# A change to a kernel

A Trainium2 kernel in raw Bass. Each change is traced through the code before it is run; then its result is given, and at the end why.

## The inputs

The reference program's inputs, by name, type and shape:

~~~text
x: float32 [128, 128, 128]
adj: float32 [128, 128, 128]
nodemask: float32 [128, 128]
L0_gnn_W1: float32 [5, 128, 256]
L0_gnn_b1: float32 [5, 256]
L0_gnn_W2: float32 [5, 256, 128]
L0_gnn_b2: float32 [5, 128]
L0_gnn_fusion_w: float32 [5]
L0_ffn_Wg: float32 [8, 128]
L0_ffn_bg: float32 [8]
L0_ffn_W1: float32 [8, 512, 128]
L0_ffn_b1: float32 [8, 512]
L0_ffn_W2: float32 [8, 128, 512]
L0_ffn_b2: float32 [8, 128]
L1_gnn_W: float32 [128, 128]
L1_gnn_b: float32 [128]
L1_ffn_sW1: float32 [128, 128]
L1_ffn_sb1: float32 [128]
L1_ffn_sW2: float32 [128, 128]
L1_ffn_sb2: float32 [128]
L1_ffn_sW3: float32 [128, 128]
L1_ffn_sb3: float32 [128]
L1_ffn_eW1: float32 [4, 128, 128]
L1_ffn_eb1: float32 [4, 128]
L1_ffn_eW2: float32 [4, 128, 64]
L1_ffn_eb2: float32 [4, 64]
L1_ffn_eW3: float32 [4, 64, 128]
L1_ffn_eb3: float32 [4, 128]
L1_ffn_gW: float32 [128, 4]
L1_ffn_gb: float32 [4]
~~~

## The kernel

This version passes the check below. Parts that the changes do not touch are left out, as marked.

~~~python
import numpy as np
import concourse.bass as bass
from concourse import mybir
from contextlib import ExitStack
F32 = mybir.dt.float32
F16 = mybir.dt.float16
F32R = mybir.dt.float32r
I32 = mybir.dt.int32
ALU = mybir.AluOpType
ACT = mybir.ActivationFunctionType
AX = mybir.AxisListType
P = 128
B = 128
N = P
D = P
R = 4
# ... lines 17 to 19 left out
GN = [len(g) for g in GROUPS]
GPT = [P // n for n in GN]
GB = [-(-(-(-B // k)) // R) for k in GPT]
GOFF = [sum(GN[:g]) for g in range(len(GROUPS))]
GR = sum(GN)
NGB = sum(GB)
GHID = 256
# ... lines 27 to 38 left out
def consts():
    i = np.arange(P)
    ident = np.eye(P, dtype=np.float32)
    sel = np.zeros((GR, P), np.float32)
    for g, nodes in enumerate(GROUPS):
        for n, node in enumerate(nodes):
            sel[GOFF[g] + n, node] = 1
    before = (i[:, None] < i[None, :]).astype(np.float32)
    b8 = (np.arange(E0)[None, :] < np.arange(E0)[:, None]).astype(np.float32)
    cf = np.concatenate([
        ident,
        np.broadcast_to(np.arange(E0, 0, -1, dtype=np.float32), (P, E0)),
        np.broadcast_to(b8.reshape(1, -1), (P, E0 * E0)),
        np.broadcast_to(np.arange(P, dtype=np.float32), (P, P)),
# ... lines 53 to 57 left out
        np.broadcast_to(np.arange(P, dtype=np.float32), (P, P)),
# ... lines 59 to 64 left out
    return cf, ch, sel, selp
# ... lines 66 to 69 left out
def build(nc, x_tok, x_grp, a_grp, w_grp, fus, wg, bg, w_exp, a_t, w_gcn, b_gcn, mask_t,
# ... lines 71 to 76 left out
    with top:
        def alloc(ctx, name, shape, dt=F32):
            return ctx.enter_context(nc.sbuf_tensor(name, shape, dt))
        def bank(ctx, name, shape, dt=F32):
            return ctx.enter_context(nc.psum_tensor(name, shape, dt))
        def sem(name):
            return top.enter_context(nc.semaphore(name))
        def pair(name):
            return [sem(name + "_even"), sem(name + "_odd")]
        def turns(eng, n, body):
            body(0, 0, True, False)
            body(0, 1, True, True)
            with eng.Fori(2, n - 1, 2) as i:
                body(i, 0, True, True)
                body(i, 1, True, True)
            body(n, 0, False, True)
        def turns3(eng, n, body):
            body(0, 0, True, False, False)
            body(0, 1, True, True, False)
            with eng.Fori(2, n - 1, 2) as i:
                body(i, 0, True, True, True)
# ... lines 98 to 103 stand in the diff
        mhalf = alloc(top, "mhalf", [P, 2 * R])
        ident = cf[:, CF_ID:CF_ID + P]
        pos_i = alloc(top, "pos_i", [P, 2, B], I32)
        prob = alloc(top, "prob", [P, 2, B])
        ids = alloc(top, "ids", [P, NCOL], I32)
        texp = alloc(top, "texp", [P, NTP], I32)
        x_loaded = sem("x_loaded")
        half_set = sem("half_set")
        passed = sem("passed")
        with ExitStack() as ctx:
            xg = [alloc(ctx, f"xg{p}", [P, R, D]) for p in range(2)]
            ar = [alloc(ctx, f"ar{p}", [P, R, P]) for p in range(2)]
            ag = [alloc(ctx, f"ag{p}", [P, R, P]) for p in range(2)]
            ah = [alloc(ctx, f"ah{p}", [P, R, P]) for p in range(2)]
            wj = [alloc(ctx, f"wj{p}", [P, GWID]) for p in range(2)]
            ones = alloc(ctx, "ones", [P, 1])
            fw = alloc(ctx, "fw", [P, 5])
            fe = alloc(ctx, "fe", [P, 5])
            fm = alloc(ctx, "fm", [P, 4])
            wb = alloc(ctx, "wb", [P, NGB])
            st = [alloc(ctx, f"st{p}", [P, R, 6]) for p in range(2)]
            mv = [alloc(ctx, f"mv{p}", [P, R, 2]) for p in range(2)]
            pre = [alloc(ctx, f"pre{p}", [P, 2 * R]) for p in range(2)]
            root = [alloc(ctx, f"root{p}", [P, 2 * R]) for p in range(2)]
# ... lines 128 to 139 left out
            p_deg = bank(ctx, "p_deg", [P, 512])
            p_y = bank(ctx, "p_y", [P, R, D])
            p_t = bank(ctx, "p_t", [P, R, D])
            p_h = [bank(ctx, f"p_h{c}", [P, W]) for c in range(2)]
            p_z = bank(ctx, "p_z", [P, R, D])
            p_o = bank(ctx, "p_o", [P, R, D])
            c_loaded = sem("g_consts_loaded")
            loaded = pair("g_loaded")
# ... lines 148 to 155 left out
            stat_s = sem("g_stat_s")
            mv_s = sem("g_mv_s")
            pre_s = sem("g_pre_s")
            pre_ready = sem("g_pre_ready")
            root_done = sem("g_root_done")
# ... lines 161 to 164 left out
            t_done = sem("g_t_done")
# ... lines 166 to 173 left out
            stored = pair("g_stored")
            batch_of = [(g, b) for g in range(len(GROUPS)) for b in range(GB[g])]
            with nc.Block() as block:
                @block.sync
                def _(sp):
# ... lines 179 to 181 left out
                    def load(j):
                        sp.dma_start(xg[j % 2][:, :, :], x_grp[j]).then_inc(loaded[j % 2], 16)
                        sp.dma_start(ar[j % 2][:, :, :], a_grp[j]).then_inc(loaded[j % 2], 16)
                    def store(j):
                        g, b = batch_of[j]
                        rows = GPT[g] * GN[g]
                        dst = c_d[g][b * R * rows:(b + 1) * R * rows, :].rearrange("(k r) d -> r k d", r=rows)
                        sp.wait_ge(orl_ready, j + 1)
                        sp.dma_start(dst, orl[j % 2][0:rows, :, :]).then_inc(stored[j % 2], 16)
                    load(0)
                    load(1)
                    for j in range(NGB + 3):
# ... lines 194 to 199 left out
                        if j % 2 == 0 and j < NGB:
                            n = B * j // NGB, B * (j + 2) // NGB
                            sp.dma_start(xtok[:, n[0]:n[1], :], x_tok[:, n[0]:n[1], :]).then_inc(x_loaded, 16)
# ... lines 203 to 206 left out
                    sp.wait_ge(stored[0], 16 * (NGB // 2) + 1)
                    sp.wait_ge(stored[1], 16 * (NGB // 2) + 1)
                    sp.wait_ge(x_loaded, 16 * (NGB // 2))
                @block.gpsimd
                def _(pool):
                    nc.gpsimd.memset(mhalf[:, :], -0.5).then_inc(half_set, 1)
                    pool.wait_ge(half_set, 1)
                    pool.wait_ge(c_loaded, 48)
                    plus = ident.unsqueeze(1).to_broadcast([P, R, P])
                    def body(i, p, first, middle, back):
                        j = i + p
                        if first:
                            pool.wait_ge(loaded[p], 16 * i + 32)
                            if middle:
                                pool.wait_ge(y_done, j)
                            nc.gpsimd.tensor_tensor(ag[p][:, :, :], ar[p][:, :, :], plus, ALU.add)\
                              .then_inc(ag_ready, 1)
                            pool.wait_ge(pre_ready, j + 1)
                            nc.gpsimd.tensor_tensor(root[p][:, :], pre[p][:, :], mhalf[:, :], ALU.pow)\
                              .then_inc(root_done, 1)
                            if back:
                                pool.wait_ge(o_done, j - 1)
                            nc.gpsimd.tensor_tensor(ah[p][:, :, :], ar[p][:, :, :], plus, ALU.add)\
                              .then_inc(ah_ready, 1)
                    turns3(pool, NGB, body)
                @block.scalar
                def _(act):
                    act.sem_inc(stored[0], 1)
                    act.sem_inc(stored[1], 1)
                    act.wait_ge(fus_s, 2)
                    nc.scalar.activation(fe[:, :], fe[:, :], ACT.Exp).then_inc(fus_exp, 1)
                    def body(i, p, first, middle, back):
                        j = i + p
                        q = 1 - p
                        if middle:
                            act.wait_ge(t_done, j)
                            nc.scalar.activation(yt[:, :], p_t[:, :, :].rearrange("p r d -> p (r d)"), ACT.Copy)\
                              .then_inc(yt_ready, 1)
                            for c in range(2):
                                act.wait_ge(h_done, 2 * j + c - 1)
                                nc.scalar.activation(ht[:, c, :], p_h[c][:, :], ACT.Relu,
                                                     bias=wj[q][:, GHID + 2 * D + c:GHID + 2 * D + c + 1])\
                                  .then_inc(ht_ready, 1)
                        if back:
                            act.wait_ge(os_ready, j)
                            act.wait_ge(stored[p], 8 * i - 15)
                            nc.scalar.activation(orl[p][:, :, :], os_[p][:, :, :], ACT.Relu).then_inc(orl_ready, 1)
                    turns3(act, NGB, body)
                @block.tensor
                def _(pe):
                    def body(i, p, first, middle, back):
                        j = i + p
                        q = 1 - p
                        if middle:
                            pe.wait_ge(xs_ready, j)
                            for k in range(R):
                                last = nc.tensor.matmul(p_y[:, k, :], ag[q][:, k, :], xs[q][:, k, :],
                                                        start=True, stop=True)
                            last.then_inc(y_done, 1)
                        if back:
                            pe.wait_ge(ht_ready, 2 * j - 2)
                            for k in range(R):
                                for c in range(2):
                                    last = nc.tensor.matmul(p_z[:, k, :], ht[:, c, k * P:(k + 1) * P],
                                                            wj[p][:, GHID + c * D:GHID + (c + 1) * D],
                                                            start=(c == 0), stop=(c == 1))
                            last.then_inc(z_done, 1)
                        if first:
                            pe.wait_ge(ag_ready, j + 1)
                            for k in range(R):
                                last = nc.tensor.matmul(p_deg[:, k:k + 1], ag[p][:, k, :], ones[:, :],
                                                        start=True, stop=True)
                            last.then_inc(deg_done, 1)
                        if middle:
                            pe.wait_ge(ys_ready, j)
                            for k in range(R):
                                last = nc.tensor.transpose(p_t[:, k, :], ys[:, k, :], ident)
                            last.then_inc(t_done, 1)
                        if back:
                            pe.wait_ge(zs_ready, j - 1)
                            pe.wait_ge(ah_ready, j - 1)
                            pe.wait_ge(os_ready, j - 1)
                            for k in range(R):
                                last = nc.tensor.matmul(p_o[:, k, :], ah[p][:, k, :], zs[:, k, :],
                                                        start=True, stop=True)
                            last.then_inc(o_done, 1)
                        if middle:
                            pe.wait_ge(w_loaded[q], 8 * i + 16 if p else 8 * i)
                            pe.wait_ge(yt_ready, j)
                            for c in range(2):
                                nc.tensor.matmul(p_h[c][:, :], wj[q][:, c * P:(c + 1) * P], yt[:, :],
                                                 start=True, stop=True).then_inc(h_done, 1)
                    pe.wait_ge(set_, 1)
                    pe.wait_ge(c_loaded, 48)
                    turns3(pe, NGB, body)
                @block.vector
                def _(dve):
# ... lines 304 to 320 left out
                    dve.sem_inc(os_ready, 1)
                    def body(i, p, first, middle, back):
                        j = i + p
                        q = 1 - p
                        if first:
                            dve.wait_ge(loaded[p], 16 * i + 32)
                            for k in range(R):
                                last = nc.vector.bn_stats(st[p][:, k, :], xg[p][:, k, :])
                            last.then_inc(stat_s, 1)
                        if middle:
# ... lines 331 to 334 left out
                        if first:
                            dve.wait_ge(stat_s, j + 1)
                            dve.sem_inc(passed, 1)
                            for k in range(R):
                                last = nc.vector.bn_aggr(mv[p][:, k, :], st[p][:, k, :])
                            last.then_inc(mv_s, 1)
                            dve.wait_ge(mv_s, j + 1)
                            nc.vector.tensor_scalar(pre[p][:, 0:R], mv[p][:, :, 1], 1e-5, None, ALU.add)
# ... lines 343 to 347 left out
                        if first:
# ... lines 349 to 352 left out
                            nc.vector.tensor_tensor(pre[p][:, R:2 * R], p_deg[:, 0:R], nz[p][:, :], ALU.add)\
                              .then_inc(pre_ready, 1)
                            nc.vector.tensor_scalar(nz[p][:, :], nz[p][:, :], -1.0, 1.0, ALU.mult, ALU.add)\
                              .then_inc(dinv_s, 1)
                        if middle:
# ... lines 358 to 360 left out
                            nc.vector.tensor_scalar(wdi[q][:, :], dinv[q][:, :], wb[:, bass.ds(j - 1, 1)], None,
                                                    ALU.mult)
                            nc.vector.tensor_scalar(b2w[q][:, :], wj[q][:, GWID - D:GWID], wb[:, bass.ds(j - 1, 1)],
                                                    None, ALU.mult).then_inc(b2_s, 1)
                        if first:
                            dve.wait_ge(dinv_s, 3 * j + 1)
                            dve.wait_ge(root_done, j + 1)
                            nc.vector.tensor_tensor(dinv[p][:, :], nz[p][:, :], root[p][:, R:2 * R], ALU.mult)\
                              .then_inc(dinv_s, 1)
                            dve.wait_ge(dinv_s, 3 * j + 2)
                            nc.vector.tensor_tensor(dsc[p][:, :], dinv[p][:, :], root[p][:, 0:R], ALU.mult)\
                              .then_inc(dinv_s, 1)
                            dve.wait_ge(dinv_s, 3 * j + 3)
                            for k in range(R):
                                last = nc.vector.tensor_scalar(xs[p][:, k, :], xg[p][:, k, :], mv[p][:, k, 0:1],
                                                               dsc[p][:, k:k + 1], ALU.subtract, ALU.mult)
                            last.then_inc(xs_ready, 1)
                        if back:
                            dve.wait_ge(o_done, j - 1)
                            dve.wait_ge(b2_s, j - 1)
                            for k in range(R):
                                last = nc.vector.scalar_tensor_tensor(os_[p][:, k, :], p_o[:, k, :],
                                                                      wdi[p][:, k:k + 1], b2w[p][:, :],
                                                                      ALU.mult, ALU.add)
                            last.then_inc(os_ready, 1)
                    turns3(dve, NGB, body)
        lgp = top.enter_context(ExitStack())
        lg = alloc(lgp, "lg", [P, B, E0])
        with ExitStack() as ctx:
            RG = 2 * R
            NB = B // RG
            ct = [alloc(ctx, f"ct{p}", [GR, RG, D]) for p in range(2)]
            sel = alloc(ctx, "sel", [GR, P])
            wgt = alloc(ctx, "wgt", [P, E0])
            bgs = alloc(ctx, "bgs", [P, E0])
            st = alloc(ctx, "gst", [P, RG, 6])
            mv = [alloc(ctx, f"gmv{p}", [P, RG, 2]) for p in range(2)]
            pre = [alloc(ctx, f"gpre{p}", [P, RG]) for p in range(2)]
            root = [alloc(ctx, f"groot{p}", [P, RG]) for p in range(2)]
# ... lines 400 to 406 stand in the diff
            loaded = pair("r_loaded")
            sel_done = sem("r_sel_done")
            x1_ready = sem("r_x1_ready")
            stat_s = sem("r_stat_s")
            mv_s = sem("r_mv_s")
            pre_ready = sem("r_pre_ready")
            root_done = sem("r_root_done")
            nb_ready = sem("r_nb_ready")
            xl_ready = sem("r_xl_ready")
            t_done = sem("r_t_done")
            xt_ready = sem("r_xt_ready")
            lg_done = sem("r_lg_done")
            lg_ready = sem("r_lg_ready")
            stored = pair("r_stored")
            with nc.Block() as block:
                @block.sync
                def _(sp):
                    def load(j, p):
                        for g in range(len(GROUPS)):
                            src = c_d[g][0:B * GN[g], :].rearrange("(b n) d -> n b d", n=GN[g])
                            sp.dma_start(ct[p][GOFF[g]:GOFF[g] + GN[g], :, :], src[:, bass.ds(RG * j, RG), :])\
                              .then_inc(loaded[p], 16)
                    def store(j, p):
                        sp.wait_ge(xl_ready, 2 * j + 2)
                        sp.dma_start(xln_d.rearrange("(b n) d -> n b d", n=N)[:, bass.ds(RG * j, RG), :],
                                     xl[p][:, :, :]).then_inc(stored[p], 16)
                    load(0, 0)
                    sp.dma_start(sel[:, :], sel_d).then_inc(c_loaded, 16)
                    sp.dma_start(wgt[:, :], wg).then_inc(c_loaded, 16)
                    sp.dma_start(bgs[:, :], bg).then_inc(c_loaded, 16)
                    load(1, 1)
                    with sp.Fori(0, NB - 3, 2) as i:
                        for p in range(2):
                            sp.wait_ge(sel_done, i + p + 1)
                            load(i + p + 2, p)
                            store(i + p, p)
                    store(NB - 2, 0)
                    store(NB - 1, 1)
                    for p in range(2):
# ... lines 446 to 545 stand in the diff
            top_s = [alloc(ctx, f"top_s{k}", [P, B]) for k in range(2)]
            pm = alloc(ctx, "pm", [P, B])
            dif = alloc(ctx, "dif", [P, B])
            mb = alloc(ctx, "mb", [P, B, E0], F16)
            tot = alloc(ctx, "tot", [P, E0], F16)
            tu = alloc(ctx, "tu", [P, E0, B], F16)
            cnt_i = alloc(ctx, "cnt_i", [P, E0], I32)
            ntl = alloc(ctx, "ntl", [P, E0])
            b8 = alloc(ctx, "b8", [P, E0, E0])
            base = alloc(ctx, "base", [P, E0])
            end = alloc(ctx, "end", [P, E0])
            base_r = alloc(ctx, "base_r", [P, E0])
            posf = alloc(ctx, "posf", [P, E0, B])
            pos_f = alloc(ctx, "pos_f", [P, 2, B])
            lo_i = alloc(ctx, "lo_i", [P, 2, B], I32)
            hi_i = alloc(ctx, "hi_i", [P, 2, B], I32)
            lo_f = alloc(ctx, "lo_f", [P, 2, B])
            hi_f = alloc(ctx, "hi_f", [P, 2, B])
            tge = alloc(ctx, "tge", [P, NTP, E0])
            tex = alloc(ctx, "tex", [P, NTP])
            lp = [alloc(ctx, f"lp{k}", [P, P], F16) for k in range(4)]
# ... lines 567 to 570 left out
            p_rank = bank(ctx, "p_rank", [P, E0, B])
            p_tot = bank(ctx, "p_tot", [P, 512])
            p_cnt = bank(ctx, "p_cnt", [P, 512])
            p_ip = bank(ctx, "p_ip", [P, 512])
            p_it = bank(ctx, "p_it", [P, 512])
# ... lines 576 to 588 left out
            with nc.Block() as block:
# ... lines 590 to 597 left out
                def _(pe):
# ... lines 599 to 615 left out
                    with pe.Fori(0, B - 1, 2) as i:
# ... lines 617 to 628 left out
                def _(dve):
# ... lines 630 to 636 left out
                    src = lg
                    for k in range(2):
# ... lines 639 to 646 left out
                        if k == 0:
                            step(nc.vector.scalar_tensor_tensor(flat(lg), flat(mask[0]), BIG, flat(lg),
                                                                ALU.mult, ALU.add))
                    nc.vector.tensor_tensor(mb[:, :, :], mask[0][:, :, :], mask[1][:, :, :], ALU.add)\
# ... lines 651 to 659 left out
                    step(nc.vector.tensor_scalar(cnt_i[:, :], p_cnt[:, 0:E0], float(TILE - 1), None, ALU.add))
# ... lines 661 to 666 left out
                    step(nc.vector.tensor_reduce(base[:, :], b8[:, :, :], AX.X, ALU.add))
                    nc.vector.tensor_tensor(end[:, :], base[:, :], ntl[:, :], ALU.add)
# ... lines 669 to 672 left out
                    step(nc.vector.tensor_reduce(tex[:, :], tge[:, :, :], AX.X, ALU.add))
                    step(nc.vector.tensor_scalar(texp[:, :], tex[:, :], float(E0 - 1), None, ALU.min))
                    for hb in range(2):
                        dve.wait_ge(rank_done, hb + 1)
                        e = slice(hb * E0 // 2, (hb + 1) * E0 // 2)
                        step(nc.vector.tensor_tensor(posf[:, e, :], p_rank[:, e, :],
                                                     base_r[:, e].unsqueeze(2).to_broadcast([P, E0 // 2, B]), ALU.add))
                    for k in range(2):
                        step(nc.vector.tensor_tensor(wide[:, :, :], mask[k][:, :, :],
                                                     posf[:, :, :].rearrange("p e b -> p b e"), ALU.mult))
                        step(nc.vector.tensor_reduce(pos_f[:, k, :], wide[:, :, :], AX.X, ALU.add))
# ... lines 684 to 690 left out
                    step(nc.vector.tensor_scalar(pm[:, :], dif[:, :], 1.0, None, ALU.add))
# ... lines 692 to 695 left out
                    def one_hots(j, p):
                        for k in range(2):
                            m = 2 * p + k
                            nc.vector.tensor_scalar(lp[m][:, :], iota, lo_f[:, k, bass.ds(j, 1)],
                                                    cf[:, CF_P:CF_P + 1], ALU.is_equal, ALU.mult)
                            nc.vector.tensor_scalar(lt[m][:, :], iota, lo_f[:, k, bass.ds(j, 1)],
                                                    cf[:, bass.ds(j + CF_T, 1)], ALU.is_equal, ALU.mult)
                            last = nc.vector.tensor_scalar(hh[m][:, :], iota_h, hi_f[:, k, bass.ds(j, 1)], None,
# ... lines 704 to 707 left out
                    with dve.Fori(2, B - 1, 2) as i:
# ... lines 709 to 713 left out
                    step(nc.vector.tensor_tensor(idf[:, :], idf[:, :], p_ip[:, 0:NCOL], ALU.add))
                    step(nc.vector.tensor_copy(ids[:, :], idf[:, :]))
        lgp.close()
        with ExitStack() as ctx:
# ... lines 718 to 725 left out
            p_x = bank(ctx, "p_ex", [P, R, D])
            p_h = [bank(ctx, f"p_eh{c}", [P, W]) for c in range(HC)]
            p_y = [bank(ctx, f"p_ey{p}", [P, W]) for p in range(2)]
            p_yo = bank(ctx, "p_eyo", [P, R, D])
# ... lines 730 to 737 left out
            xt_ready = sem("e_xt_ready")
# ... lines 739 to 744 left out
            stored = pair("e_stored")
            with nc.Block() as block:
                @block.sync
                def _(sp):
                    sp.dma_start(wall[:, :, :], w_exp).then_inc(w_loaded, 16)
                    dst = y_d.rearrange("(t p) d -> p t d", p=P)
                    with sp.Fori(0, NTP - 1, 2) as i:
                        for p in range(2):
                            sp.wait_ge(yo_ready, i + p + 1)
                            sp.dma_start(dst[:, bass.ds((i + p) * R, R), :], yo[p][:, :, :]).then_inc(stored[p], 16)
                    for p in range(2):
                        sp.wait_ge(stored[p], 8 * NTP + 1)
                @block.gpsimd
                def _(pool):
                    def gather(j, p):
                        nc.gpsimd.tensor_copy(idx[p][:, :], ids[:, bass.ds(j * R, R)]).then_inc(idx_ready, 1)
                        pool.wait_ge(idx_ready, j + 1)
                        pool.sem_inc(passed, 1)
                        for k in range(R):
                            pool.indirect_dma_start(
                                out=xg[p][:, k, :], out_offset=None, in_=xln_d,
                                in_offset=bass.IndirectOffsetOnAxis(ap=idx[p][:, k:k + 1], axis=0))\
# ... lines 767 to 769 left out
                    with pool.Fori(2, NTP - 1, 2) as i:
# ... lines 771 to 774 left out
                def _(act):
                    def evacuate(j, p):
                        act.wait_ge(x_done, j + 1)
                        nc.scalar.activation(xt[p][:, :], p_x[:, :, :].rearrange("p r d -> p (r d)"), ACT.Copy)\
                          .then_inc(xt_ready, 1)
                    def hidden(j, p):
                        for c in range(HC):
                            act.wait_ge(h_done, HC * j + c + 1)
                            nc.scalar.activation(ht[p][:, c, :], p_h[c][:, :], ACT.Relu,
                                                 bias=wc[p][:, CB1 + c:CB1 + c + 1]).then_inc(ht_ready, 1)
                    evacuate(0, 0)
                    with act.Fori(0, NTP - 3, 2) as i:
# ... lines 787 to 793 left out
                def _(pe):
                    def transpose_x(j, p, half):
                        pe.wait_ge(gathered[p], half * 16 * R + 16 * R)
                        for k in range(R):
                            last = nc.tensor.transpose(p_x[:, k, :], xg[p][:, k, :], ident)
# ... lines 799 to 807 left out
                    def transpose_y(j, p):
                        pe.wait_ge(yt_ready, j + 1)
                        for k in range(R):
                            last = nc.tensor.transpose(p_yo[:, k, :], yt[p][:, k * P:(k + 1) * P], ident)
                        last.then_inc(yo_done, 1)
                    def turn(i, p, after, before):
                        j = i + p
                        pe.wait_ge(wc_ready, j + 1)
                        pe.wait_ge(xt_ready, j + 1)
# ... lines 817 to 822 left out
                        if after:
                            if isinstance(i, int):
                                transpose_x(j + 1, 1 - p, (j + 1) // 2)
                            else:
                                pe.wait_ge(gathered[1 - p], (i + 2 * p) * (8 * R) + 16 * R)
                                for k in range(R):
                                    last = nc.tensor.transpose(p_x[:, k, :], xg[1 - p][:, k, :], ident)
# ... lines 830 to 837 left out
                    with pe.Fori(2, NTP - 3, 2) as i:
# ... lines 839 to 844 left out
                def _(dve):
                    dve.sem_inc(stored[0], 1)
                    dve.sem_inc(stored[1], 1)
                    def take(j, p):
                        e = dve.value_load(texp[0:1, bass.ds(j, 1)], min_val=0, max_val=E0 - 1)
                        nc.vector.tensor_copy(wc[p][:, :], wall[:, bass.ds(e, 1), :].rearrange("p a w -> p (a w)"))\
                          .then_inc(wc_ready, 1)
                    def rows(i, p):
                        j = i + p
                        dve.wait_ge(y_done, j + 1)
                        nc.vector.tensor_scalar(yt[p][:, :], p_y[p][:, :], wc[p][:, CB1 + HC:CB1 + HC + 1], None,
                                                ALU.add).then_inc(yt_ready, 1)
                    def turned(i, p):
                        j = i + p
                        dve.wait_ge(yo_done, j + 1)
                        dve.wait_ge(stored[p], 8 * i + 1)
# ... lines 861 to 864 left out
                    with dve.Fori(0, NTP - 3, 2) as i:
                        for p in range(2):
                            rows(i, p)
# ... lines 868 to 870 left out
                    for p in range(2):
                        rows(NTP - 2, p)
                        turned(NTP - 2, p)
        with ExitStack() as ctx:
            NB = B // R
# ... lines 876 to 894 left out
            st = [alloc(ctx, f"st_l{k}", [P, R, 6]) for k in range(2)]
            mv = [alloc(ctx, f"mv_l{k}", [P, R, 2]) for k in range(2)]
            pre = [alloc(ctx, f"pre_l{k}", [P, 2 * R]) for k in range(2)]
            root = [alloc(ctx, f"root_l{k}", [P, 2 * R]) for k in range(2)]
            rd = alloc(ctx, "rd", [P, R])
            nb = [alloc(ctx, f"nb{k}", [P, R]) for k in range(2)]
# ... lines 901 to 916 left out
            p_h = [bank(ctx, f"p_lh{k}", [P, W]) for k in range(2)]
            p_t = bank(ctx, "p_lt", [P, R, D])
            p_hl = bank(ctx, "p_hl", [P, R, D])
            p_ag = bank(ctx, "p_ag", [P, R, D])
            p_sm = bank(ctx, "p_sm", [P, 512])
            p_cb = bank(ctx, "p_cb", [P, R, D])
            p_out = bank(ctx, "p_out", [P, R, D])
# ... lines 924 to 935 left out
            pre_ready = [sem(f"l_pre_ready{k}") for k in range(2)]
            root_done = [sem(f"l_root_done{k}") for k in range(2)]
            nb_ready = [sem(f"l_nb_ready{k}") for k in range(2)]
# ... lines 939 to 944 left out
            t_done = sem("l_t_done")
# ... lines 946 to 951 left out
            lg_done = sem("l_lg_done")
# ... lines 953 to 963 left out
            stored = pair("l_stored")
            SX = 17
            NC = 13
            with nc.Block() as block:
                @block.sync
                def _(sp):
                    def load(j, p):
                        sp.dma_start(at[p][:, :, :], a_t[:, bass.ds(R * j, R), :]).then_inc(a_loaded[p], 16)
                    def store(j, p):
                        sp.wait_ge(out_ready, j + 2)
                        sp.dma_start(out.rearrange("b n d -> n b d")[:, bass.ds(R * j, R), :], outx[p][:, :, :])\
                          .then_inc(stored[p], 16)
# ... lines 976 to 984 left out
                    with sp.Fori(0, NB - 5, 2) as i:
# ... lines 986 to 989 left out
                    sp.wait_ge(ag_done, NB - 2)
                    load(NB - 1, 1)
                    for j in range(NB - 4, NB):
                        store(j, j % 2)
                    for p in range(2):
                        sp.wait_ge(stored[p], 8 * NB + 1)
                @block.gpsimd
                def _(pool):
                    def gather(j, p):
                        nc.gpsimd.tensor_copy(idx[p][:, :, :], pos_i[:, :, bass.ds(R * j, R)]).then_inc(idx_ready, 1)
                        pool.wait_ge(idx_ready, j + 1)
                        pool.sem_inc(passed, 1)
                        for c in range(2):
                            for k in range(R):
                                pool.indirect_dma_start(
                                    out=yg[p][:, c, k, :], out_offset=None, in_=y_d,
                                    in_offset=bass.IndirectOffsetOnAxis(ap=idx[p][:, c, k:k + 1], axis=0))\
                                    .then_inc(gathered[p], 16)
                    def plus_one(j, p, n):
                        pool.wait_ge(a_loaded[p], n)
                        nc.gpsimd.tensor_tensor(at[p][:, :, :], at[p][:, :, :],
                                                ident.unsqueeze(1).to_broadcast([P, R, P]), ALU.add)\
                          .then_inc(a_ready, 1)
                    def roots(n, k):
                        pool.wait_ge(pre_ready[k], n)
                        w = (2 - k) * R
                        nc.gpsimd.tensor_tensor(root[k][:, 0:w], pre[k][:, 0:w], mhalf[:, 0:w], ALU.pow)\
                          .then_inc(root_done[k], 1)
# ... lines 1018 to 1035 left out
                    pool.wait_ge(x2_ready, 2 * (NB - 3) + 2)
# ... lines 1037 to 1043 left out
                def _(act):
                    act.sem_inc(stored[0], 1)
                    act.sem_inc(stored[1], 1)
                    act.wait_ge(c_loaded, 16 * NC)
                    act.wait_ge(set_, 2)
                    def relu(c, u, dst, bias):
                        act.wait_ge(h_done, 8 * c + u + 1)
                        nc.scalar.activation(dst, p_h[u % 2][:, :], ACT.Relu, bias=bias).then_inc(h_ready, 1)
                    def normalise(j, k, scale):
                        act.wait_ge(nb_ready[k], j + 1)
                        act.sem_inc(passed, 1)
# ... lines 1055 to 1059 left out
                    def body(i, p, first, middle, back):
                        j = i + p
                        if middle:
                            act.wait_ge(t_done, 2 * j - 1)
                            nc.scalar.activation(x3t[:, :], flat(p_t), ACT.Copy).then_inc(x3t_ready, 1)
                        if back:
                            relu(j - 2, 0, he[0][:, :], be[:, 0:1])
                            act.wait_ge(d_ready, 2 * j - 3)
                            nc.scalar.activation(sm[1][:, :, :], sm[1][:, :, :], ACT.Exp).then_inc(exp_done, 1)
                            relu(j - 2, 1, he[1][:, :], be[:, 1:2])
                        if middle:
                            act.wait_ge(ag_done, j)
                            for k in range(R):
                                last = nc.scalar.activation(gr[:, k, :], p_ag[:, k, :], ACT.Relu, scale=dm[:, k:k + 1])
                            last.then_inc(gr_ready, 1)
                        if back:
                            relu(j - 2, 2, he[2][:, :], be[:, 2:3])
                            relu(j - 2, 3, he[3][:, :], be[:, 3:4])
                            act.wait_ge(d_ready, 2 * j - 2)
                            nc.scalar.activation(sv[4][:, :], sv[4][:, :], ACT.Exp).then_inc(exp_done, 1)
                            relu(j - 2, 4, hs[0][:, :], bs[:, 0:1])
                            relu(j - 2, 5, rp[0][:, :], be[:, E1:E1 + 1])
                            relu(j - 2, 6, rp[1][:, :], be[:, E1 + 1:E1 + 2])
                            relu(j - 2, 7, hs[1][:, :], bs[:, 1:2])
                            act.wait_ge(ct_done, j - 1)
                            nc.scalar.activation(cwt[0:3 * R * E1, :], p_sm[0:3 * R * E1, CT:CT + P], ACT.Copy)\
                              .then_inc(cwt_ready, 1)
                        if middle:
                            normalise(j - 1, 1, root[1])
                            act.wait_ge(t_done, 2 * j)
                            nc.scalar.activation(x4t[:, :], flat(p_t), ACT.Copy).then_inc(x4t_ready, 1)
                        if first:
                            normalise(j, 0, rd)
                    turns3(act, NB, body)
                @block.tensor
                def _(pe):
# ... lines 1096 to 1107 left out
                    def second(c, u, pair_):
# ... lines 1109 to 1111 left out
                    def body(i, p, first, middle, back):
# ... lines 1113 to 1115 left out
                        if middle:
# ... lines 1117 to 1119 left out
                            last.then_inc(t_done, 1)
# ... lines 1121 to 1148 left out
                        if back:
# ... lines 1150 to 1153 left out
                            nc.tensor.transpose(p_sm[:, CT:CT + P],
                                                cws[:, :, :, :].rearrange("p c r e -> p (c r e)").bitcast(F32),
                                                ident).then_inc(ct_done, 1)
# ... lines 1157 to 1165 left out
                        if middle:
# ... lines 1167 to 1169 left out
                            last.then_inc(t_done, 1)
# ... lines 1171 to 1177 left out
                        if middle:
# ... lines 1179 to 1182 left out
                            last.then_inc(lg_done, 1)
# ... lines 1184 to 1187 left out
                def _(dve):
                    dve.sem_inc(h_ready, 2)
                    dve.sem_inc(out_ready, 1)
# ... lines 1191 to 1214 left out
                    def body(i, p, first, middle, back):
# ... lines 1216 to 1237 left out
                        if back:
                            dve.wait_ge(lg_done, j - 1)
# ... lines 1240 to 1301 left out
                        if first:
                            dve.wait_ge(x2_ready, 2 * j + 2)
                            dve.sem_inc(passed, 1)
# ... lines 1305 to 1314 left out
                        if middle:
                            dve.wait_ge(gr_ready, j)
                            batch = xtok[:, bass.ds(R * b, R), :]
                            nc.vector.tensor_tensor(batch, batch, gr[:, :, :], ALU.add).then_inc(x3_ready, 1)
# ... lines 1319 to 1323 left out
                        if middle:
                            dve.wait_ge(x3_ready, j)
                            dve.sem_inc(passed, 1)
# ... lines 1327 to 1346 left out
                        if middle:
                            dve.wait_ge(ln[1], 2 * j - 1)
                            dve.sem_inc(passed, 1)
# ... lines 1350 to 1357 left out
                        if middle:
                            dve.wait_ge(ln[1], 2 * j)
                            nc.vector.tensor_scalar(pre[1][:, 0:R], mv[1][:, :, 1], 1e-5, None, ALU.add)\
                              .then_inc(pre_ready[1], 1)
# ... lines 1362 to 1376 left out
                        if first:
                            dve.wait_ge(ln[0], 2 * j + 1)
                            dve.sem_inc(passed, 1)
# ... lines 1380 to 1386 left out
                        if first:
                            dve.wait_ge(ln[0], 2 * j + 2)
                            nc.vector.tensor_scalar(pre[0][:, 0:R], mv[0][:, :, 1], 1e-5, None, ALU.add)\
                              .then_inc(pre_ready[0], 1)
                        if middle:
                            dve.wait_ge(root_done[1], j)
                            nc.vector.scalar_tensor_tensor(nb[1][:, :], mv[1][:, :, 0], -1.0, root[1][:, 0:R],
                                                           ALU.mult, ALU.mult).then_inc(nb_ready[1], 1)
# ... lines 1395 to 1404 left out
                        if first:
                            dve.wait_ge(root_done[0], j + 1)
# ... lines 1407 to 1411 left out
                            nc.vector.scalar_tensor_tensor(nb[0][:, :], mv[0][:, :, 0], -1.0, rd[:, :],
                                                           ALU.mult, ALU.mult).then_inc(nb_ready[0], 1)
                        if back:
                            dve.wait_ge(out_done, j - 1)
                            dve.wait_ge(stored[p], 8 * i - 15)
                            nc.vector.tensor_tensor(outx[p][:, :, :], xtok[:, bass.ds(R * (j - 2), R), :],
                                                    p_out[:, :, :], ALU.add).then_inc(out_ready, 1)
                    turns3(dve, NB, body)
def layout(x, adj, nodemask, L0_gnn_W1, L0_gnn_b1, L0_gnn_W2, L0_gnn_b2, L0_gnn_fusion_w, L0_ffn_Wg, L0_ffn_bg,
# ... lines 1421 to 1429 left out
    for g, nodes in enumerate(GROUPS):
        n, per = GN[g], GPT[g]
        for b in range(GB[g]):
            for k in range(R):
                first = (b * R + k) * per
# ... lines 1435 to 1447 left out
        np.zeros((P, E0, 1), f)], axis=2)
# ... lines 1449 to 1453 left out
    cf, ch, sel, selp = consts()
# ... lines 1455 to 1478 left out
~~~

## The check

Each version is built for the chip and then run in the instruction-level simulator with its race detector on. The run must end, and the outputs must be finite and agree with the reference within bounds. A version can fail by a data race, a semaphore race, a deadlock, NaN or inf, wrong values, a read of memory that it has not written, or a refusal by the build. The simulator fills memory that was never written with NaN and refuses most reads of bytes that still belong to an earlier tile.

## Change 1, to the kernel above

~~~diff
--- before.py
+++ after.py
@@ -98,6 +98,14 @@
                 body(i, 1, True, True, True)
             body(n, 0, False, True, True)
             body(n, 1, False, False, True)
+        def turns4(eng, n, body):
+            for j in range(4):
+                body(j - j % 2, j % 2, True, j >= 1, j >= 2, j >= 3)
+            with eng.Fori(4, n - 1, 2) as i:
+                body(i, 0, True, True, True, True)
+                body(i, 1, True, True, True, True)
+            for j in range(n, n + 3):
+                body(j - j % 2, j % 2, False, j < n + 1, j < n + 2, True)
         xtok = alloc(top, "xtok", [P, B, D])
         cf = alloc(top, "cf", [P, CF_W])
         ch = alloc(top, "ch", [P, CH_W], F16)
@@ -400,7 +408,7 @@
             nb = [alloc(ctx, f"gnb{p}", [P, RG]) for p in range(2)]
             xl = [alloc(ctx, f"xl{p}", [P, RG, D]) for p in range(2)]
             xt = alloc(ctx, "gxt", [P, 2, W])
-            p_sel = bank(ctx, "p_sel", [P, RG, D])
+            p_sel = [bank(ctx, f"p_sel{p}", [P, RG, D]) for p in range(2)]
             p_t = [bank(ctx, f"p_gt{h}", [P, R, D]) for h in range(2)]
             p_lg = bank(ctx, "p_lg", [P, 512])
             c_loaded = sem("r_consts_loaded")
@@ -446,100 +454,104 @@
                         sp.wait_ge(stored[p], 8 * NB + 1)
                 @block.gpsimd
                 def _(pool):
-                    with pool.Fori(0, NB - 1, 2) as i:
+                    def roots(j, p):
+                        pool.wait_ge(pre_ready, j + 1)
+                        nc.gpsimd.tensor_tensor(root[p][:, :], pre[p][:, :], mhalf[:, 0:RG], ALU.pow)\
+                          .then_inc(root_done, 1)
+                    roots(0, 0)
+                    roots(1, 1)
+                    with pool.Fori(2, NB - 1, 2) as i:
                         for p in range(2):
-                            pool.wait_ge(pre_ready, i + p + 1)
-                            nc.gpsimd.tensor_tensor(root[p][:, :], pre[p][:, :], mhalf[:, 0:RG], ALU.pow)\
-                              .then_inc(root_done, 1)
+                            pool.wait_ge(xl_ready, 2 * (i + p) - 2)
+                            roots(i + p, p)
                 @block.scalar
                 def _(act):
-                    def body(i, p, first, middle, back):
+                    def body(i, p, first, second, third, last_):
                         j = i + p
-                        q = 1 - p
-                        if middle:
-                            act.wait_ge(stored[q], 8 * i + 1 if p else 8 * i - 15)
-                            act.wait_ge(nb_ready, j)
+                        if third:
+                            act.wait_ge(stored[p], 8 * i - 15)
+                            act.wait_ge(nb_ready, j - 1)
                             act.sem_inc(passed, 1)
                             for k in range(RG):
                                 ins = nc.scalar.activation(
-                                    xl[q][:, k, :],
-                                    xtok[:, bass.ds(RG * (j - 1) + k, 1), :].rearrange("p a d -> p (a d)"),
-                                    ACT.Identity, scale=root[q][:, k:k + 1], bias=nb[q][:, k:k + 1])
+                                    xl[p][:, k, :],
+                                    xtok[:, bass.ds(RG * (j - 2) + k, 1), :].rearrange("p a d -> p (a d)"),
+                                    ACT.Identity, scale=root[p][:, k:k + 1], bias=nb[p][:, k:k + 1])
                                 if k % R == R - 1:
                                     ins.then_inc(xl_ready, 1)
                             for h in range(2):
-                                act.wait_ge(t_done, 2 * j - 1 + h)
+                                act.wait_ge(t_done, 2 * j - 3 + h)
                                 nc.scalar.activation(xt[:, h, :], p_t[h][:, :, :].rearrange("p r d -> p (r d)"),
                                                      ACT.Copy).then_inc(xt_ready, 1)
-                    turns3(act, NB, body)
+                    turns4(act, NB, body)
                 @block.tensor
                 def _(pe):
-                    def body(i, p, first, middle, back):
+                    def body(i, p, first, second, third, last_):
                         j = i + p
-                        q = 1 - p
-                        if back:
-                            pe.wait_ge(xt_ready, 2 * j - 2)
-                            pe.wait_ge(lg_ready, j - 1)
+                        if first:
+                            pe.wait_ge(loaded[p], 40 * i + 80)
+                            if third:
+                                pe.wait_ge(x1_ready, j - 1)
+                            for h in range(2):
+                                last = nc.tensor.matmul(
+                                    p_sel[p][:, h * R:(h + 1) * R, :].rearrange("p r d -> p (r d)"), sel[:, :],
+                                    ct[p][:, h * R:(h + 1) * R, :].rearrange("p r d -> p (r d)"),
+                                    start=True, stop=True)
+                            last.then_inc(sel_done, 1)
+                        if last_:
+                            pe.wait_ge(xt_ready, 2 * j - 4)
+                            pe.wait_ge(lg_ready, j - 2)
                             for k in range(RG):
                                 last = nc.tensor.matmul(p_lg[:, k * E0:(k + 1) * E0],
                                                         xt[:, k // R, (k % R) * P:(k % R + 1) * P], wgt[:, :],
                                                         start=True, stop=True)
                             last.then_inc(lg_done, 1)
-                        if first:
-                            pe.wait_ge(loaded[p], 40 * i + 80)
-                            if middle:
-                                pe.wait_ge(x1_ready, j)
+                        if third:
                             for h in range(2):
-                                last = nc.tensor.matmul(
-                                    p_sel[:, h * R:(h + 1) * R, :].rearrange("p r d -> p (r d)"), sel[:, :],
-                                    ct[p][:, h * R:(h + 1) * R, :].rearrange("p r d -> p (r d)"),
-                                    start=True, stop=True)
-                            last.then_inc(sel_done, 1)
-                        if middle:
-                            for h in range(2):
-                                pe.wait_ge(xl_ready, 2 * j - 1 + h)
+                                pe.wait_ge(xl_ready, 2 * j - 3 + h)
                                 for k in range(R):
-                                    last = nc.tensor.transpose(p_t[h][:, k, :], xl[q][:, h * R + k, :], ident)
+                                    last = nc.tensor.transpose(p_t[h][:, k, :], xl[p][:, h * R + k, :], ident)
                                 last.then_inc(t_done, 1)
                     pe.wait_ge(c_loaded, 48)
-                    turns3(pe, NB, body)
+                    turns4(pe, NB, body)
                 @block.vector
                 def _(dve):
                     dve.sem_inc(stored[0], 1)
                     dve.sem_inc(stored[1], 1)
                     dve.sem_inc(lg_ready, 1)
                     dve.wait_ge(c_loaded, 48)
-                    def body(i, p, first, middle, back):
+                    def body(i, p, first, second, third, last_):
                         j = i + p
                         q = 1 - p
-                        if middle:
-                            dve.wait_ge(root_done, j)
-                            nc.vector.scalar_tensor_tensor(nb[q][:, :], mv[q][:, :, 0], -1.0, root[q][:, :],
+                        b = j - 1
+                        if third:
+                            dve.wait_ge(root_done, j - 1)
+                            nc.vector.scalar_tensor_tensor(nb[p][:, :], mv[p][:, :, 0], -1.0, root[p][:, :],
                                                            ALU.mult, ALU.mult).then_inc(nb_ready, 1)
-                        if back:
-                            dve.wait_ge(lg_done, j - 1)
-                            nc.vector.tensor_tensor(lg[:, bass.ds(RG * (j - 2), RG), :],
+                        if second:
+                            rows = xtok[:, bass.ds(RG * b, RG), :]
+                            dve.wait_ge(sel_done, j)
+                            nc.vector.tensor_tensor(rows, rows, p_sel[q][:, :, :], ALU.add).then_inc(x1_ready, 1)
+                            dve.wait_ge(x1_ready, j)
+                            dve.sem_inc(passed, 1)
+                            for k in range(RG):
+                                last = nc.vector.bn_stats(st[:, k, :], xtok[:, bass.ds(RG * b + k, 1), :])
+                            last.then_inc(stat_s, 1)
+                            dve.wait_ge(stat_s, j)
+                            dve.sem_inc(passed, 1)
+                            for k in range(RG):
+                                last = nc.vector.bn_aggr(mv[q][:, k, :], st[:, k, :])
+                            last.then_inc(mv_s, 1)
+                            dve.wait_ge(mv_s, j)
+                            nc.vector.tensor_scalar(pre[q][:, :], mv[q][:, :, 1], 1e-5, None, ALU.add)\
+                              .then_inc(pre_ready, 1)
+                        if last_:
+                            dve.wait_ge(lg_done, j - 2)
+                            nc.vector.tensor_tensor(lg[:, bass.ds(RG * (j - 3), RG), :],
                                                     p_lg[:, 0:RG * E0].rearrange("p (b e) -> p b e", e=E0),
                                                     bgs[:, :].unsqueeze(1).to_broadcast([P, RG, E0]), ALU.add)\
                               .then_inc(lg_ready, 1)
-                        if first:
-                            rows = xtok[:, bass.ds(RG * j, RG), :]
-                            dve.wait_ge(sel_done, j + 1)
-                            nc.vector.tensor_tensor(rows, rows, p_sel[:, :, :], ALU.add).then_inc(x1_ready, 1)
-                            dve.wait_ge(x1_ready, j + 1)
-                            dve.sem_inc(passed, 1)
-                            for k in range(RG):
-                                last = nc.vector.bn_stats(st[:, k, :], xtok[:, bass.ds(RG * j + k, 1), :])
-                            last.then_inc(stat_s, 1)
-                            dve.wait_ge(stat_s, j + 1)
-                            dve.sem_inc(passed, 1)
-                            for k in range(RG):
-                                last = nc.vector.bn_aggr(mv[p][:, k, :], st[:, k, :])
-                            last.then_inc(mv_s, 1)
-                            dve.wait_ge(mv_s, j + 1)
-                            nc.vector.tensor_scalar(pre[p][:, :], mv[p][:, :, 1], 1e-5, None, ALU.add)\
-                              .then_inc(pre_ready, 1)
-                    turns3(dve, NB, body)
+                    turns4(dve, NB, body)
         with ExitStack() as ctx:
             wide = alloc(ctx, "wide", [P, B, E0])
             mask = [alloc(ctx, f"mask{k}", [P, B, E0]) for k in range(2)]
~~~

### Trace

1. Hunks in order.
 - `turns4` is added: a four-stage driver with flags first, second, third, last_.
 - `p_sel` becomes two PSUM tensors, `[P, RG, D]` each.
 - Pool: `roots(j, p)` is peeled for 0 and 1, and the loop gains a wait on `xl_ready`.
 - ACT: normalise and evacuate move from batch j-1 (buffers q) to batch j-2 (buffers p).
 - PE: order is now select (batch j), logits (j-3), transposes (j-2), with new counts on `x1_ready`, `xt_ready`, `lg_ready`, `xl_ready`.
 - DVE: `nb` for j-2, add and statistics for j-1, logits to `lg` for j-3.

2. Driver. NB = 128/8 = 16. The head gives turns 0 to 3: (0,0,T,F,F,F), (0,1,T,T,F,F), (2,0,T,T,T,F), (2,1,T,T,T,T). `Fori(4, n - 1, 2)` takes i = 4 to 14, so turns 4 to 15. The tail: 16 is (16,0,F,T,T,T), 17 is (16,1,F,F,T,T), 18 is (18,0,F,F,F,T). First covers batches 0 to 15, second (j-1) turns 1 to 16, third (j-2) turns 2 to 17, last_ (j-3) turns 3 to 18. Each stage runs 16 times; the last logits write rows 120 to 127. Batches j and j-2 have parity p, j-1 and j-3 parity q, matching the indices used.

3. PSUM space. One `p_sel` tensor is 8*128*4 = 4096 bytes, two banks. Two of them take 4, `p_t` takes 2, `p_lg` 1: 7 of 8. Each select matmul writes 512 fp32, one bank, and `p_lg` uses RG*E0 columns as before.

4. Can PE overwrite `p_sel[p]` before DVE reads it? Turn j waits `pe.wait_ge(x1_ready, j - 1)` if third. Batch b's add brings `x1_ready` to b+1, so j-1 means batch j-2, the previous user of that parity. Turn 2 waits 1, turn 15 waits 14. DVE reads `p_sel[q]` after `sel_done` >= j, batch j-1. While PE writes one tensor DVE reads the other, in other banks. No collision.

5. `loaded[p]` >= 40*i+80: each load is five increments of 16 by the count the wait uses, so i = 0 wants 80, i = 2 wants 160. `load(j+2)` still waits `sel_done` >= j+1, so later DMAs cannot fill an earlier count, and `ct` is not overwritten early.

6. Statistics. At turn j DVE waits `x1_ready`, `stat_s`, `mv_s` >= j, each the count after batch j-1. `mv[q]` is written in turn j; `nb` reads it as `mv[p]` in turn j+1, after the `mv_s` wait. Overwriting `mv` comes a turn after its `nb` read, behind DVE's waits on `x1_ready` and `stat_s`, which DVE instructions issued after that read raise. For `pre[q]` the earlier reader is Pool's batch j-3; DVE has by then waited `root_done` >= j-1, which covers it. At turn 2 the `nb` block, and its wait for 1, precedes the second block.

7. Is `root[p]` overwritten while ACT still scales with it? The DVE chain used to run close behind; now Pool can be ahead. Pool waits `xl_ready, 2 * (i + p) - 2` before batch j: 2 at batch 2, 28 at batch 15. Batch j-2's second half leaves `xl_ready` at 2(j-2)+2 = 2j-2. ACT is strict FIFO by the Trainium skill (TensorE page), so the increment at k = 7 follows all eight reads, and DVE's read came before through `nb_ready`. That closes `root`.

8. `nb[p]`: DVE writes batch j-2 while ACT could read batch j-4. DVE first waits `root_done` >= j-1, which is Pool's batch j-2, itself issued after `xl_ready` >= 2(j-2)-2 = 2j-6, the end of batch j-4. At turn 4 this is 2, batch 0. Ordered, through Pool.

9. ACT waits. `nb_ready` >= j-1 is batch j-2. `stored[p]` starts at 1 from DVE and gains 16 per store; batch j-4 is store number i/2-1 on that parity, giving 8i-15. i = 2 wants 1, i = 4 wants 17, i = 16 wants 113. Store j-2 needs the `xl_ready` of this very turn, so only one DMA per parity is in flight and no later increment can meet the wait. PE's read of `xl[p]` for batch j-4 closed with ACT's `t_done` waits of turn j-2.

10. `xt` and `p_t`. ACT waits `t_done` >= 2j-3+h; batch j-2's halves give 2j-3 and 2j-2. PE issues the logits of batch j-3 before those transposes, and matmuls complete in program order by the Trainium skill (TensorE page), so `xt` is read before ACT rewrites it. PE writes `p_t` after `xt_ready` >= 2j-4, both halves of batch j-3. Turn 2 has no last_ and is the first writer. Transposes wait 2j-3+h on `xl_ready`: turn 2 wants 1 and 2.

11. `p_lg`: `lg_ready` starts at 1, batch j-4 brings it to j-2, the value waited for. Turn 3 passes on 1, turn 18 wants 16 = 1+15. DVE's `lg_done` >= j-2 is batch j-3.

12. Does moving select ahead of transposes close a cycle? Load j on sync comes after `store(j - 3)`, which needs `xl_ready` 2j-4, made by ACT in turn j-1. PE at turn j has already met the same value in its turn j-1 transposes, so the load does not depend on PE's turn j. DVE turn j needs `sel_done` j from PE turn j-1, Pool batch j-2 (statistics of DVE turn j-1, `xl` of ACT turn j-2), and at its end `lg_done` from PE turn j, which needs `x1_ready` j-1, `lg_ready` j-2 from DVE turn j-1 and `xt_ready` from ACT turn j-1. Every edge points back. Sync ends on `stored` >= 129 = 1+8*16, met by eight stores.

13. Operands: Pool touches only SBUF (`root`, `pre`, `mhalf`), and DVE's add has one PSUM input. No new buffer is read before its matmul writes it.

14. All counts agree and no open ordering remains. The riskiest access is the write of `nb[p]`, guarded through Pool's new `pool.wait_ge(xl_ready, 2 * (i + p) - 2)` and DVE's `root_done` wait; both counts are exact. The forecast is a pass.

Verdict before the run: it passes the check (chance of passing: 93 in 100).

### Result

The version passed the check.

## Why change 1 passed

A near version failed with a data race:

~~~text
RaceCondition: Single-core race (core 0)
WRITE(groot0) without proper synchronization with prior op READ(groot0) which is Activation instruction #66, but this WRITE is only synchronized with Activation instructions through #65.
Prior Instruction I-845 : ACT Activation out=[dt.float32@xl0_set:[[1024, 128], [1, 128]]] in=[dt.float32@xtok_set:[[16384, 128], [1, 128]], dt.float32@gnb0_set:[[8, 128], [1, 1]], dt.float32@groot0_set:[[8, 128], [1, 1]], 0] func=ActivationFunctionType.Identity 
[cut]
~~~

From that version to this one:

~~~diff
--- before.py
+++ after.py
@@ -455,9 +455,14 @@
                 @block.gpsimd
                 def _(pool):
-                    with pool.Fori(0, NB - 1, 2) as i:
+                    def roots(j, p):
+                        pool.wait_ge(pre_ready, j + 1)
+                        nc.gpsimd.tensor_tensor(root[p][:, :], pre[p][:, :], mhalf[:, 0:RG], ALU.pow)\
+                          .then_inc(root_done, 1)
+                    roots(0, 0)
+                    roots(1, 1)
+                    with pool.Fori(2, NB - 1, 2) as i:
                         for p in range(2):
-                            pool.wait_ge(pre_ready, i + p + 1)
-                            nc.gpsimd.tensor_tensor(root[p][:, :], pre[p][:, :], mhalf[:, 0:RG], ALU.pow)\
-                              .then_inc(root_done, 1)
+                            pool.wait_ge(xl_ready, 2 * (i + p) - 2)
+                            roots(i + p, p)
                 @block.scalar
                 def _(act):
~~~

The place most likely to break was `root[p]`. Normalisation of batch j-2 now runs in ACT's turn j, one turn later than before, with `scale=root[p][:, k:k + 1]`. Pool writes the same `root[p]` for batch j.

In the near version Pool waited only for `pre_ready` at `i + p + 1`. DVE raises that for batch j in its turn j+1, after waits that cover `root_done` for batch j-1 and `sel_done`; none of them waits for ACT's last read of batch j-2. The message names this pair: a WRITE of `groot0` against the READ by `Activation instruction #66`, ordered only through #65. I-845 reads `groot0` as scale and writes `xl0`.

The passing version adds `pool.wait_ge(xl_ready, 2 * (i + p) - 2)`. ACT raises `xl_ready` twice per batch, at k = 3 and k = 7, so batch j-2 ends at 2(j-2)+2 = 2j-2. Batch 2 waits for 2, batch 15 for 28. The second increment sits on the last of the eight activations, and the Trainium skill (TensorE page) calls ACT's queue strict FIFO. The rule is from the message and the code: a write to a reused buffer must be ordered after the last read by another engine, here by Pool's wait on `xl_ready`.

The same wait reaches `nb[p]` through `root_done`.

The trace in hindsight. The forecast was right. Step 7 decided it: it asked whether Pool overwrites `root[p]` under ACT's reads and closed it with the added wait and the count 2j-2. Step 8 is sound too: batch j-4 ends at 2j-6, so 2 at turn 4. Step 12 says "Load j on sync comes after `store(j - 3)`, which needs `xl_ready` 2j-4". The code gives that order, 2(j-3)+2 is 2j-4, and ACT makes it in turn j-1, as the step says, so its conclusion stands. Step 5's five increments per load rest on `GROUPS`, which is left out, though `40 * i + 80` agrees with it. The pass settles the doubt about a cycle in step 12 for the simulator; a chip run is not run.

To carry over. When a consumer on one engine is moved a pipeline turn later, check each double-buffered operand it reads, small scale and bias tiles included, for a wait that makes the next writer follow that consumer's last read.
